# A change to a kernel

A Trainium2 kernel in Tile for eight cores. Each change is traced through the code before it is run; then its result is given, and at the end why.

## The inputs

From the reference program:

~~~python
kernel_name = 'mk_xattn_ffn_d1_seqx_r4_92d52c'
~~~

The reference program's inputs, by name, type and shape, before any split over the cores:

~~~text
x: bfloat16 [16, 256, 512]
ctx_2048: bfloat16 [16, 256, 512]
L0_ffn_W1: bfloat16 [2048, 512]
L0_ffn_W2: bfloat16 [512, 2048]
~~~

## The kernel

This version passes the check below.

~~~python
import numpy as np
from contextlib import ExitStack
import concourse.bass as bass
from concourse import mybir
from concourse.replica_groups import PhysicalAddress, get_dma_mask_from_physical, logical_to_physical_core_id
from concourse.masks import make_identity
F32 = mybir.dt.float32
BF16 = mybir.dt.bfloat16
I16 = mybir.dt.int16
I32 = mybir.dt.int32
ALU = mybir.AluOpType
ACT = mybir.ActivationFunctionType
AX = mybir.AxisListType
P = 128
GROUPS = [list(range(8))]
ALL = ("core_a", "core_b", "hbm")
PSUM = bass.MemoryType.PSUM
def input_shard_spec():
    return {
        "x": (ALL, None, None),
        "ctx_2048": (ALL, None, None),
        "L0_ffn_W1": (ALL, None),
        "L0_ffn_W2": (None, ALL),
    }
REDO = 'res x bs hi_ lo_ av ve r nm xm am ma mb mx qs xi dq xq fl xc z th g ab m gp hm sf sb sp sc rsb hd gi gc dn y'.split()
SAFE = 1e26
SEND = (mybir.EngineType.Pool,)
ORDER = """
c0 x2 c1 x0 c2 x1 c3 w1 x3 w2 wz wu4 wu1 wu18 st0 wu2 ag0 wu23 ve0 wab1 wp10 rs0 vp0 wp11 wc10 ap0 vc0 wp20
wab2 st2 s000 e000 s001 st1 wu22 e001 vp1 ag2 ag1 st3 s002 vp2 e002 ag3 s003 ve vc1 rs vp3 vc2 e003 s010 wc11
ap1 e010 s011 vc3 ap3 e011 pw ap2 s012 own e012 sendp parts s013 e013 s100 tot mw th pv00 lo10 wc20/ACT lo11
hi11 tn11 s101 e100 nr00 hi20 pv01 e101 hi10 s102 tn10 nr01 sendw10 s103 all10 sendw11 e102 lo20/DVE res0 e103
tn20 s110 bs0 e110 s111 sendw20 av0 hi_0 pv10 ve20 e111 ma0 lo_0 all11 r20 s112 s113 nr10 e112 x10/DVE wp21
e113 s200 mb0 mx0 qs0 xi0 dq0 wc21/ACT s201 xq0 all20 pv11 lo21/DVE e200 hi21 fl0 e201 nr11 xc0/ACT s202 s203
tn21 res1 e202 e203 sendw21 lo_1 z00 all21 bs1 av1 th00 pv20 hi_1 ve21 ma1 mb1 x11 r21 nr20 s210 z03 g00 e210
th03 s211 s212 ab00 g03 e211 z01 s213 e212 mx1 dq1 qs1 z02 xi1 e213 xq1 th01 s300 pv21 g01 th02 nr21 s301 e300
fl1 res2 g02 e301 s302 ab01 bs2 s303 xc1/ACT z10 e302 av2 e303 nm2 x12/DVE ve22 ab02 z11 r22 xm2 pv30 th10
ab03 am2 th11 nr30 s310 e310 s311 m10 wu20 mx2 wu21 qs2 g10 gp0 dq2 e311 s312 xi2 wu16 e312 g11 s313 z13
xq2/ACT hm0 sf0 fl2 e313 sb0 rsb0 sp0 ab10 xc2/ACT sc0 z12 gi03/DVE gi01/Pool pv31 gi00 th13 th12 gc00 gi02
g13 nr31 dn000 bad gc03 res3 gc02/DVE gc01 flagp g12 flag bs3 dn001 branch x13 av3 nm3 ve23 dn002 xm3 r23 ab11
am3 z20 mx3 dq3 qs3 xi3 xq3/ACT ab12 g20 ab13 z21 m11 ab20 fl3 xc3/ACT gp1 hm1 dn003 sf1 sb1 g21 sp1 rsb1 hd1
sc1 z31 gi11 gi13 gi10 gc10 z30 gc11/ACT ab21 gi12 gc13/ACT hd0 dn100 gc12 m12 g30 y00 g31 gp2 ab30 dn101 hm2
ys00 ab31 z32 yr00 sf2 sb2 sp2 rsb2 gi23 g32 z33 ab32 g33 hd2 dn102 gi20 ab33 gc20/ACT out00 dn103 m13 gc23
dn200 gi21 gc21 gi22 gc22/Pool y10 gp3 hm3 ys10 dn201 sf3 sb3 rsb3 yr10 hd3 sp3 gi30 dn202 gc30/Pool gi33
gc33/Pool dn203 gi31 gc31/Pool gi32 dn300 gc32/Pool y20 out10 dn301 ys20 yr20 dn302 dn303 y30 dn310 ys30 dn311
yr30 dn312 dn313 y31 out20 ys31 yr31 out30 out31
""".split()
class Plan:
    INIT = {"ACT": 2.95, "Pool": 2.1}
    def __init__(self, slots):
        self.ops, self.slots, self.done = {}, slots, []
    def pending(self, name):
        return any(name in o["frees"] and n not in self.done for n, o in self.ops.items())
    def add(self, name, eng, dur, deps, fn, alloc=None, frees=(), bias=0.0, alts={}):
        assert name not in self.ops, name
        self.ops[name] = dict(
            name=name, eng=eng, dur=dur, deps=list(deps), fn=fn, alloc=alloc, frees=list(frees), bias=bias, alts=alts
        )
    def run(self):
        order = [n.split("/") for n in ORDER]
        for n, *eng in order:
            if eng:
                assert eng[0] in self.ops[n]["alts"]
                self.ops[n]["eng"] = eng[0]
        names = [n for n, *_ in order]
        assert sorted(names) == sorted(n for n in self.ops if n in names or not n.startswith("wu"))
        for n in names:
            assert all(d in self.done for d in self.ops[n]["deps"]), n
            self.done.append(n)
            self.ops[n]["fn"]()
class Kernel:
    def __init__(self, tc, ins, outs, es):
        self.tc, self.nc = tc, tc.nc
        self.x, self.ctx, self.w1, self.w2 = ins["x"], ins["ctx_2048"], ins["L0_ffn_W1"], ins["L0_ffn_W2"]
        self.out = outs[0]
        pool = lambda name, bufs, **kw: es.enter_context(tc.tile_pool(name=name, bufs=bufs, **kw))
        self.const = pool("const", 1)
        self.work = pool("work", 2)
        self.small = pool("small", 4)
        self.quad = pool("quad", 4)
        self.ps = {tag: pool("ps_" + tag, 2, space=PSUM) for tag in "saf"}
        self.v = {}
    def eng(self, name):
        return getattr(self.nc, {"DVE": "vector", "Pool": "gpsimd", "ACT": "scalar"}[self.plan.ops[name]["eng"]])
    def copy(self, name, out, in_):
        e = self.eng(name)
        (e.copy if e is self.nc.scalar else e.tensor_copy)(out, in_)
    def c(self, name, shape, dt):
        if self.redo:
            return self.v[name]
        t = self.const.tile(shape, dt, name=name)
        self.v[name] = t
        return t
    def w(self, name, shape, dt, tag):
        if self.redo and self.plan.pending(name):
            return self.v[name]
        tag = "r" + tag if self.redo else tag
        pool = self.quad if tag.endswith("gp") else self.work
        t = pool.tile(shape, dt, tag=tag, name=name)
        self.v[name] = t
        return t
    def s(self, name, n=1, dt=F32):
        if self.redo:
            return self.v[name]
        t = self.const.tile([P, n], dt, name=name)
        self.v[name] = t
        return t
    def p(self, name, shape, dt, tag):
        if self.redo and self.plan.pending(name):
            return self.v[name]
        tag = "s" if self.redo else tag
        t = self.ps[tag].tile(shape, dt, tag=tag, name=name)
        self.v[name] = t
        return t
    def send(self, dst, src, key, pattern="R p f -> S p R f"):
        recv = self.cc.sems[self.sent]
        self.sent += 1
        inc = self.cc.remote_dma_broadcast_einops(dst, src, remote_sem=recv, repeat=pattern)
        self.cc.wait_inc(recv, inc, acquire=[dst])
    def gather(self, every, mine, rows):
        nc, recv = self.nc, self.cc.sems[self.sent]
        self.sent += 1
        for arm in self.tc.SwitchCoreId([mybir.EngineType.Pool, mybir.EngineType.SP]):
            rank = arm.logical % 8
            phys = [logical_to_physical_core_id(arm.logical - rank + r, arm.node_id_4) for r in range(8)]
            masks = [get_dma_mask_from_physical(p, phys[0]) for p in phys]
            if rank:
                to = PhysicalAddress.from_phys(phys[0])
                self.cc.remote_dma(
                    every[:, rank],
                    mine,
                    remote_sem=recv,
                    pid=to.pnc,
                    routing_id=to.rid,
                    dma_engine_mask=masks[rank],
                )
            else:
                self.cc.wait_inc(recv, sum(m.bit_count() for m in masks[1:]), acquire=[every])
                nc.sync.dma_start(out=rows[:, 0], in_=mine)
                nc.sync.dma_start(out=rows[:, 1:8], in_=every[:, 1:8])
    def load(self):
        nc, c = self.nc, self.c
        xr = self.x[:, :, :].rearrange("b (u p) m -> p (b u) m", p=P)
        cr = self.ctx[:, :, :].rearrange("b (u p) m -> p (b u) m", p=P)
        self.xall = c("xall", [P, 4, 512], BF16)
        self.xs = [self.xall[:, t] for t in range(4)]
        self.call = c("call", [P, 4, 512], BF16)
        self.cs = [self.call[:, t] for t in range(4)]
        w1t, w2t = c("w1t", [P, 2, 512], BF16), c("w2t", [P, 4, 256], BF16)
        nc.sync.dma_start(out=self.xs[0], in_=xr[:, 0])
        nc.scalar.dma_start(out=w1t[:], in_=self.w1[:, :].rearrange("(j p) d -> p j d", p=P))
        nc.sync.dma_start(out=self.cs[0], in_=cr[:, 0])
        nc.scalar.dma_start(out=w2t[:], in_=self.w2[:, :].rearrange("(k p) f -> p k f", p=P))
        for t in range(1, 4):
            nc.sync.dma_start(out=self.xs[t], in_=xr[:, t])
        for t in range(1, 4):
            nc.sync.dma_start(out=self.cs[t], in_=cr[:, t])
        self.yall = [c(f"yall{t}", [P, 8, 512], BF16) for t in range(4)]
        self.fill = c("fill", [P, 512], BF16)
        nc.vector.memset(self.fill[:].bitcast(F32), 1.0)
        half = self.half = c("half", [P, 4], F32)
        nc.gpsimd.memset(half[:], -0.5)
        warm = c("warm", [P, 2], F32)
        nc.scalar.activation(warm[:, 0:1], half[:, 0:1], ACT.Exp)
        idf = c("idf", [P, P], F32)
        make_identity(nc, idf[:])
        self.idb = c("idb", [P, P], BF16)
        nc.vector.tensor_copy(self.idb[:], idf[:])
        self.ones = c("ones", [P, P], F32)
        nc.vector.memset(self.ones[:], 1.0)
        self.rd = c("rd", [P, 8, 8], F32)
        self.mv = c("mv", [P, 4, 2], F32)
        self.ve = c("ve", [P, 4], F32)
        self.rs = c("rs", [P, 4], F32)
        self.qall = c("qall", [P, 4, 512], BF16)
        self.qn = [self.qall[:, t] for t in range(4)]
        self.vt = [c(f"vt{t}", [P, 4, 4, 33], BF16) for t in range(4)]
        self.at = [c(f"at{t}", [P, 4, P], BF16) for t in range(4)]
        self.x1 = [c(f"xx{t}", [P, 512], F32) for t in range(4)]
        self.xqt = [c(f"xqt{t}", [P, 4, P], BF16) for t in range(4)]
        self.g = 2 * [c(f"g{t}", [P, 16, P], BF16) for t in range(2)]
        self.gf = 2 * [c(f"gf{t}", [P, 16, P], BF16) for t in range(2)]
        for t in range(4):
            nc.gpsimd.memset(self.vt[t][:, :, :, 32:33], 1.0)
        self.parts = c("parts", [P, 8, 2], F32)
        self.all1 = c("all1", [P, 8, 1024], BF16)
        self.all2 = c("all2", [P, 8, 1024], BF16)
    def plan_norm1(self, t):
        nc, add = self.nc, self.plan.add
        def st():
            nc.vector.bn_stats(self.s(f"st{t}", 6)[:], self.xs[t])
        def ag():
            nc.vector.bn_aggr(self.mv[:, t, :], self.v[f"st{t}"][:])
        def ve():
            nc.gpsimd.tensor_scalar(self.ve[:, t : t + 1], self.mv[:, t, 1:2], 1e-5, None, ALU.add)
        def rs():
            nc.gpsimd.tensor_tensor(self.rs[:, t : t + 1], self.ve[:, t : t + 1], self.half[:, 0:1], ALU.pow)
        def ves():
            nc.gpsimd.tensor_scalar(self.ve[:, 1:4], self.mv[:, 1:4, 1], 1e-5, None, ALU.add)
        def rss():
            nc.gpsimd.tensor_tensor(self.rs[:, 1:4], self.ve[:, 1:4], self.half[:, 0:3], ALU.pow)
        def ap():
            nc.vector.tensor_scalar(
                self.qn[t], self.xs[t], self.mv[:, t, 0:1], self.rs[:, t : t + 1], ALU.subtract, ALU.mult
            )
        def vp():
            vp = self.p(f"vp{t}", [P, 512], BF16, "a")
            for c in range(4):
                nc.tensor.transpose(vp[:, c * P : (c + 1) * P], self.cs[t][:, c * P : (c + 1) * P], self.idb[:])
        def vc():
            src = self.v[f"vp{t}"][:].rearrange("p (c h v) -> p c h v", c=4, h=4)
            self.copy(f"vc{t}", self.vt[t][:, :, :, 0:32], src)
        add(f"st{t}", "DVE", 0.6, [f"x{t}"] + (["ap0"] if t else []), st)
        add(f"ag{t}", "DVE", 0.08, [f"st{t}"], ag)
        if t == 0:
            add("ve0", "Pool", 0.18, ["ag0"], ve)
            add("rs0", "Pool", 0.51, ["ve0"], rs)
        if t == 3:
            add("ve", "Pool", 0.18, ["ag1", "ag2", "ag3"], ves)
            add("rs", "Pool", 0.52, ["ve"], rss)
        add(f"ap{t}", "DVE", 0.33, ["rs" if t else "rs0"], ap)
        add(f"vp{t}", "PE", 0.265, [f"c{t}"], vp, alloc="a")
        add(f"vc{t}", "DVE", 0.34, [f"vp{t}"], vc, frees=[f"vp{t}"], alts={"ACT": 0.48})
    def plan_guard(self):
        nc, add = self.nc, self.plan.add
        def bad():
            b, rd = self.c("bad", [P, 2], F32), self.rd[:].rearrange("p a b -> p (a b)")
            junk = self.c("junk", [P, 64], F32)
            for i, (op, limit) in enumerate([(ALU.is_gt, SAFE), (ALU.is_lt, 1.0 / SAFE)]):
                nc.vector.tensor_scalar(junk[:], rd, limit, None, op)
                nc.vector.tensor_reduce(b[:, i : i + 1], junk[:], AX.X, ALU.max)
        def fl():
            f = self.p("flagp", [1, 1], F32, "a")
            for i in range(2):
                nc.tensor.matmul(f[:], self.v["bad"][:, i : i + 1], self.ones[:, 0:1], start=i == 0, stop=i == 1)
        def fc():
            nc.vector.tensor_copy(self.c("flag", [1, 1], I32)[:], self.v["flagp"][:])
        def br():
            flag = self.nc.values_load(self.v["flag"][0:1, 0:1])
            with self.tc.If(flag > 0, preferred_fallthrough_block=False, name="guard"):
                self.safe_attention()
        add("bad", "DVE", 0.6, [f"nr{t}{pr}" for t in range(4) for pr in range(2)], bad)
        add("flagp", "PE", 0.2, ["bad"], fl, alloc="a", bias=8.0)
        add("flag", "DVE", 0.07, ["flagp"], fc, frees=["flagp"])
        add("branch", ("PE", "ACT", "DVE", "Pool"), 0.3, ["flag"], br)
    def safe_attention(self):
        nc, v = self.nc, self.v
        scale = float(1.0 / np.sqrt(32.0))
        buf, used = self.w("fbuf", [P, 4096], BF16, "pexp"), [0]
        def part(n):
            used[0] += n
            return buf[:, used[0] - n : used[0]]
        qn, ct, e, et, qm, am = part(512), part(512), part(512), part(512), part(P), part(P)
        vs = part(528).rearrange("p (c h v) -> p c h v", c=4, h=4)
        at = part(512).rearrange("p (m n) -> p m n", m=4)
        def tile_body(t):
            one = bass.ds(t, 1)
            nc.vector.tensor_copy(qn.unsqueeze(1), self.qall[:, one, :])
            nc.vector.tensor_copy(ct.unsqueeze(1), self.call[:, one, :])
            vp = self.p("fvp", [P, 512], BF16, "s")
            for c in range(4):
                cols = slice(c * P, c * P + P)
                nc.tensor.transpose(vp[:, cols], ct[:, cols], self.idb[:])
            nc.vector.memset(vs[:, :, :, 32:33], 1.0)
            nc.vector.tensor_copy(vs[:, :, :, 0:32], vp[:].rearrange("p (c h v) -> p c h v", c=4, h=4))
            with self.tc.For_i(0, 4) as mc:
                nc.vector.tensor_copy(qm, qn[:, bass.ds(mc * P, P)])
                for j in range(4):
                    rows = slice(32 * j, 32 * j + 32)
                    s = self.p(f"fs{j}", [P, 512], F32, "s")
                    nc.tensor.matmul(s[:], qm[rows, :], ct[rows, :], start=True, stop=True)
                    mx = self.small.tile([P, 1], F32, tag="fmx", name=f"fmx{j}")
                    nc.vector.tensor_reduce(mx[:], s[:], AX.X, ALU.max)
                    nc.vector.tensor_scalar(mx[:], mx[:], -scale, None, ALU.mult)
                    nc.scalar.activation(e, s[:], ACT.Exp, bias=mx[:], scale=scale)
                    ep = self.p(f"fp{j}", [P, 512], BF16, "s")
                    for c in range(4):
                        nc.tensor.transpose(ep[:, c * P : (c + 1) * P], e[:, c * P : (c + 1) * P], self.idb[:])
                    nc.vector.tensor_copy(et, ep[:])
                    o = self.p(f"fo{j}", [P, 33], F32, "s")
                    for c in range(4):
                        nc.tensor.matmul(o[:], et[:, c * P : (c + 1) * P], vs[:, c, j, :], start=c == 0, stop=c == 3)
                    rd = self.small.tile([P, 1], F32, tag="frd", name=f"frd{j}")
                    nc.vector.reciprocal(rd[:], o[:, 32:33])
                    nc.vector.tensor_scalar(am[:, rows], o[:, 0:32], rd[:], None, ALU.mult)
                nc.vector.tensor_copy(at[:, bass.ds(mc, 1), :], am.unsqueeze(1))
            xp = self.p("fx", [P, 512], BF16, "s")
            for mc in range(4):
                nc.tensor.transpose(xp[:, mc * P : (mc + 1) * P], at[:, mc, :], self.idb[:])
            nc.vector.tensor_tensor(self.xall[:, one, :], self.xall[:, one, :], xp[:].unsqueeze(1), ALU.add)
        with self.tc.For_i(0, 4) as t:
            tile_body(t)
        for t in range(4):
            nc.vector.memset(self.at[t][:], 0.0)
        self.redo = True
        for name in list(self.plan.done):
            if name.rstrip("0123456789") in REDO:
                self.plan.ops[name]["fn"]()
        self.redo = False
    def plan_weights(self):
        nc, add, v = self.nc, self.plan.add, self.v
        flat = lambda w: v[f"w{w}t"][:].rearrange("p a b -> p (a b)")
        def ab(w):
            def go():
                if w == 1:
                    self.c("part", [P, 2], F32)
                nc.scalar.activation(
                    self.w(f"junk{w}", [P, 1024], BF16, "ab8")[:], flat(w), ACT.Abs, accum_out=v["part"][:, w - 1 : w]
                )
            return go
        def pw():
            nc.tensor.matmul(self.p("pw", [P, 2], F32, "f")[:], self.ones[:], v["part"][:], start=True, stop=True)
        def own():
            nc.vector.tensor_copy(self.c("own", [P, 2], F32)[:], v["pw"][:])
        def sendp():
            self.send(self.parts[:], v["own"][:], "parts")
        def tot():
            nc.vector.tensor_reduce(self.s("tot", 2)[:], self.parts[:].rearrange("p r f -> p f r"), AX.X, ALU.add)
        def mw():
            self.mw = self.s("mw", 2)
            nc.vector.tensor_scalar(self.mw[:], v["tot"][:], 1.0 / (2048 * 512), 1e-5, ALU.mult, ALU.max)
        def th():
            nc.vector.tensor_scalar(self.s("th", 2)[:], self.mw[:], 0.5, None, ALU.mult)
            nc.vector.tensor_scalar(self.s("nth", 2)[:], self.mw[:], -0.5, None, ALU.mult)
        def tp(w, h):
            def go():
                pt = self.p(f"wp{w}{h}", [P, 512], BF16, "f")
                src = flat(w)
                for k in range(4):
                    o = h * 512 + k * P if w == 1 else k * 256 + h * P
                    nc.tensor.transpose(pt[:, k * P : (k + 1) * P], src[:, o : o + P], self.idb[:])
            return go
        def cp(w, h):
            def go():
                self.copy(f"wc{w}{h}", self.c(f"wc{w}{h}", [P, 512], BF16)[:], v[f"wp{w}{h}"][:])
            return go
        def hi(w, h):
            def go():
                t = self.w(f"hi{w}{h}", [P, 512], BF16, "hi")
                self.eng(f"hi{w}{h}").tensor_scalar(t[:], v[f"wc{w}{h}"][:], v["th"][:, w - 1 : w], None, ALU.is_gt)
            return go
        def lo(w, h):
            def go():
                t = self.w(f"lo{w}{h}", [P, 512], BF16, "lo")
                self.eng(f"lo{w}{h}").tensor_scalar(t[:], v[f"wc{w}{h}"][:], v["nth"][:, w - 1 : w], None, ALU.is_lt)
            return go
        def tn(w, h):
            def go():
                t = self.c(f"mine{w}{h}", [P, 512], BF16)
                self.eng(f"tn{w}{h}").tensor_tensor(t[:], v[f"hi{w}{h}"][:], v[f"lo{w}{h}"][:], ALU.subtract)
            return go
        def sw(w, h):
            def go():
                every = (self.all1, self.all2)[w - 1]
                self.send(every[:, :, h * 512 : h * 512 + 512], v[f"mine{w}{h}"][:], f"all{w}{h}")
            return go
        add("wab1", "ACT", 1.04, ["w1"], ab(1))
        add("wab2", "ACT", 1.04, ["w2", "wab1"], ab(2))
        add("pw", "PE", 0.1, ["wab1", "wab2"], pw, alloc="f")
        add("own", "DVE", 0.07, ["pw"], own, frees=["pw"])
        add("sendp", "Pool", 0.1, ["own"], sendp)
        add("parts", "DMA", 0.6, ["sendp"], lambda: None)
        add("tot", "DVE", 0.09, ["parts"], tot)
        add("mw", "DVE", 0.07, ["tot"], mw)
        add("th", "DVE", 0.14, ["mw"], th)
        last = "sendp"
        for w in (1, 2):
            for h in range(2):
                n = f"{w}{h}"
                add("wp" + n, "PE", 0.265, [f"w{w}"], tp(w, h), alloc="f")
                add("wc" + n, "DVE", 0.33, ["wp" + n], cp(w, h), frees=["wp" + n], alts={"ACT": 0.48})
                eng, d1, d2 = ("DVE", 0.26, 0.33) if w == 1 else ("Pool", 1.53, 1.1)
                add("hi" + n, eng, d1, ["wc" + n, "th"], hi(w, h), alloc="hi", alts={} if w == 1 else {"DVE": 0.26})
                add("lo" + n, eng, d1, ["wc" + n, "th"], lo(w, h), alloc="lo", alts={} if w == 1 else {"DVE": 0.26})
                add("tn" + n, eng, d2, ["hi" + n, "lo" + n], tn(w, h), frees=["hi" + n, "lo" + n], alts={} if w == 1 else {"DVE": 0.33})
                add("sendw" + n, "Pool", 0.1, ["tn" + n, last], sw(w, h), bias=40.0 if w == 1 else 0.0)
                add("all" + n, "DMA", 3.2, ["sendw" + n], lambda: None)
                last = "sendw" + n
    def plan_attention(self, t):
        nc, add, v = self.nc, self.plan.add, self.v
        def sc(pr, c):
            def go():
                s = self.p(f"s{t}{pr}{c}", [P, 2, 512], F32, "s")
                for i in range(2):
                    rows = slice(32 * (pr * 2 + i), 32 * (pr * 2 + i) + 32)
                    nc.tensor.matmul(
                        s[:, i, :],
                        self.cs[t][rows, c * P : (c + 1) * P],
                        self.qn[t][rows, :],
                        start=True,
                        stop=True,
                    )
            return go
        def ex(pr, c):
            def go():
                if c == 0:
                    self.w(f"pexp{t}{pr}", [P, 4, 2, 512], BF16, "pexp")
                nc.scalar.activation(
                    v[f"pexp{t}{pr}"][:, c], v[f"s{t}{pr}{c}"][:], ACT.Exp, scale=float(1.0 / np.sqrt(32.0))
                )
            return go
        def pv(pr):
            def go():
                pv = self.p(f"pv{t}{pr}", [P, 2, 4, 33], F32, "a")
                pexp = v[f"pexp{t}{pr}"]
                for i in range(2):
                    for mc in range(4):
                        for c in range(4):
                            nc.tensor.matmul(
                                pv[:, i, mc, :],
                                pexp[:, c, i, mc * P : (mc + 1) * P],
                                self.vt[t][:, c, pr * 2 + i, :],
                                start=c == 0,
                                stop=c == 3,
                            )
            return go
        def nr(pr):
            def go():
                pv = v[f"pv{t}{pr}"]
                rd = self.rd[:, 2 * t + pr].rearrange("p (i m o) -> p i m o", i=2, o=1)
                nc.vector.reciprocal(rd, pv[:, :, :, 32:33])
                nc.vector.tensor_tensor(
                    self.at[t][:].rearrange("p m (i c) -> p i m c", c=32)[:, pr * 2 : pr * 2 + 2],
                    pv[:, :, :, 0:32],
                    rd.to_broadcast([P, 2, 4, 32]),
                    ALU.mult,
                )
            return go
        for pr in range(2):
            for c in range(4):
                n = f"{t}{pr}{c}"
                add("s" + n, "PE", 0.3, [f"ap{t}", f"c{t}"] + self.last_s, sc(pr, c), alloc="s")
                add("e" + n, "ACT", 0.91, ["s" + n] + self.last_e, ex(pr, c), alloc=None if c else "pexp", frees=["s" + n])
                self.last_s, self.last_e = ["s" + n], ["e" + n]
            add(f"pv{t}{pr}", "PE", 0.8, [f"e{t}{pr}3", f"vc{t}"], pv(pr), alloc="a", frees=[f"e{t}{pr}0"])
            add(f"nr{t}{pr}", "DVE", 0.6, [f"pv{t}{pr}"], nr(pr), frees=[f"pv{t}{pr}"])
    def plan_quant1(self, t):
        nc, add, v = self.nc, self.plan.add, self.v
        def res():
            x1p, at = self.p(f"res{t}", [P, 512], F32, "a"), self.at[t]
            nc.tensor.matmul(x1p[:], self.idb[:], self.xs[t], start=True, stop=False, skip_group_check=True)
            for mc in range(4):
                nc.tensor.matmul(
                    x1p[:, mc * P : (mc + 1) * P], at[:, mc, :], self.idb[:], start=False, stop=mc == 3, skip_group_check=True
                )
        def x1():
            self.copy(f"x1{t}", self.x1[t][:], v[f"res{t}"][:])
        def st():
            nc.vector.bn_stats(self.s(f"bs{t}", 6)[:], v[f"res{t}"][:])
        def hi():
            nc.vector.tensor_reduce(self.s(f"hi_{t}")[:], v[f"res{t}"][:], AX.X, ALU.max)
        def lo():
            nc.vector.tensor_reduce(self.s(f"lo_{t}")[:], v[f"res{t}"][:], AX.X, ALU.min)
        def ag():
            nc.vector.bn_aggr(self.s(f"mv2{t}", 2)[:], v[f"bs{t}"][:])
        def ve():
            nc.gpsimd.tensor_scalar(self.s(f"ve2{t}")[:], v[f"mv2{t}"][:, 1:2], 1e-5, None, ALU.add)
        def r2():
            nc.gpsimd.tensor_tensor(self.s(f"r2{t}")[:], v[f"ve2{t}"][:], self.half[:, 0:1], ALU.pow)
        def ma():
            nc.vector.tensor_scalar(
                self.s(f"ma{t}")[:], v[f"hi_{t}"][:], v[f"mv2{t}"][:, 0:1], 1.0 / 127.0, ALU.subtract, ALU.mult
            )
        def mb():
            nc.vector.tensor_scalar(
                self.s(f"mb{t}")[:], v[f"lo_{t}"][:], v[f"mv2{t}"][:, 0:1], -1.0 / 127.0, ALU.subtract, ALU.mult
            )
        def nm():
            nc.vector.tensor_scalar(self.s(f"nm{t}")[:], v[f"mv2{t}"][:, 0:1], -1.0, None, ALU.mult)
        def xm():
            nc.scalar.activation(
                self.w(f"xm{t}", [P, 512], F32, "xm")[:], v[f"res{t}"][:], ACT.Identity, bias=v[f"nm{t}"][:]
            )
        def am():
            nc.vector.tensor_reduce(
                self.s(f"am{t}")[:], v[f"xm{t}"][:], AX.X, ALU.max, apply_absolute_value=True
            )
        def mx2():
            nc.vector.tensor_scalar(self.s(f"mx{t}")[:], v[f"am{t}"][:], 1.0 / 127.0, floor, ALU.mult, ALU.max)
        def xi2():
            nc.vector.tensor_scalar(self.w(f"xi{t}", [P, 512], I16, "xi")[:], v[f"xm{t}"][:], v[f"qs{t}"][:], None, ALU.mult)
        floor = float(1e-5 * np.sqrt(1e-5) / 127.0)
        def mx():
            nc.vector.tensor_scalar(self.s(f"mx{t}")[:], v[f"ma{t}"][:], v[f"mb{t}"][:], floor, ALU.max, ALU.max)
        def qs():
            nc.vector.reciprocal(self.s(f"qs{t}")[:], v[f"mx{t}"][:])
        def xi():
            nc.vector.tensor_scalar(
                self.w(f"xi{t}", [P, 512], I16, "xi")[:], self.x1[t][:], v[f"mv2{t}"][:, 0:1], v[f"qs{t}"][:], ALU.subtract, ALU.mult
            )
        def dq():
            nc.gpsimd.tensor_scalar(
                self.s(f"dq{t}")[:], v[f"mx{t}"][:], v[f"r2{t}"][:], self.mw[:, 0:1], ALU.mult, ALU.mult
            )
        def xq():
            o, i, d = self.w(f"xq{t}", [P, 512], BF16, "xq")[:], v[f"xi{t}"][:], v[f"dq{t}"][:]
            if self.eng(f"xq{t}") is nc.scalar:
                nc.scalar.activation(o, i, ACT.Copy, scale=d)
            else:
                nc.vector.tensor_scalar(o, i, d, None, ALU.mult)
        def fl():
            pt = self.p(f"fl{t}", [P, 512], BF16, "a")
            for k in range(4):
                nc.tensor.transpose(pt[:, k * P : (k + 1) * P], v[f"xq{t}"][:, k * P : (k + 1) * P], self.idb[:])
        def xc():
            self.copy(f"xc{t}", self.xqt[t][:], v[f"fl{t}"][:].rearrange("p (k n) -> p k n", k=4))
        add(f"res{t}", "PE", 0.53, [f"nr{t}0", f"nr{t}1"], res, alloc="a")
        late = t >= 2
        last = [f"bs{t}"] if late else [f"lo_{t}", f"hi_{t}", f"bs{t}"]
        add(f"x1{t}", "ACT", 0.48, last, x1, frees=[f"res{t}"], alts={"DVE": 0.6})
        add(f"bs{t}", "DVE", 0.6, [f"res{t}"], st, frees=[f"res{t}"])
        if not late:
            add(f"hi_{t}", "DVE", 0.6, [f"res{t}"], hi, frees=[f"res{t}"])
            add(f"lo_{t}", "DVE", 0.6, [f"res{t}"], lo, frees=[f"res{t}"])
        add(f"av{t}", "DVE", 0.08, [f"bs{t}"], ag)
        add(f"ve2{t}", "Pool", 0.18, [f"av{t}"], ve)
        add(f"r2{t}", "Pool", 0.51, [f"ve2{t}"], r2)
        if late:
            add(f"nm{t}", "DVE", 0.07, [f"av{t}"], nm)
            add(f"xm{t}", "ACT", 0.48, [f"nm{t}", f"res{t}"], xm, alloc="xm", frees=[f"res{t}"])
            add(f"am{t}", "DVE", 0.6, [f"xm{t}"], am)
            add(f"mx{t}", "DVE", 0.13, [f"am{t}"], mx2)
        else:
            add(f"ma{t}", "DVE", 0.13, [f"hi_{t}", f"av{t}"], ma)
            add(f"mb{t}", "DVE", 0.13, [f"lo_{t}", f"av{t}"], mb)
            add(f"mx{t}", "DVE", 0.13, [f"ma{t}", f"mb{t}"], mx)
        add(f"qs{t}", "DVE", 0.08, [f"mx{t}"], qs)
        if late:
            add(f"xi{t}", "DVE", 0.46, [f"qs{t}"], xi2, alloc="xi", frees=[f"xm{t}"])
        else:
            add(f"xi{t}", "DVE", 0.46, [f"qs{t}", f"x1{t}"], xi, alloc="xi")
        add(f"dq{t}", "Pool", 0.32, [f"mx{t}", f"r2{t}", "mw"], dq)
        add(f"xq{t}", "DVE", 0.27, [f"xi{t}", f"dq{t}"], xq, alloc="xq", frees=[f"xi{t}"], alts={"ACT": 0.48})
        add(f"fl{t}", "PE", 0.265, [f"xq{t}"], fl, alloc="a", frees=[f"xq{t}"])
        add(f"xc{t}", "DVE", 0.34, [f"fl{t}"], xc, frees=[f"fl{t}"], alts={"ACT": 0.48}, bias=(30.0, 20.0, 10.0, 0.0)[t])
    def plan_ffn(self, t):
        nc, add, v = self.nc, self.plan.add, self.v
        late = t >= 2
        n = 8 if t == 2 else 4
        parts = 16 // n
        g, gf = self.g[t], self.gf[t]
        gain = 1.0 if late else 0.5
        place = ("DVE", "ACT", "DVE", "ACT") if late else ("DVE", "Pool", "Pool", "Pool")
        def up(q):
            def go():
                z = self.p(f"z{t}{q}", [P, n, P], F32, "s" if late else "f")
                for i in range(n):
                    f = q * n + i
                    r, j = f % 8, f // 8
                    for k in range(4):
                        o = j * 512 + k * P
                        nc.tensor.matmul(z[:, i, :], self.all1[:, r, o : o + P], self.xqt[t][:, k, :], start=k == 0, stop=k == 3)
            return go
        def tanh(q):
            def go():
                nc.scalar.activation(self.w(f"th{t}{q}", [P, n, P], F32, "tanh")[:], v[f"z{t}{q}"][:], ACT.Tanh, scale=0.5)
            return go
        def gg(q):
            def go():
                nc.vector.scalar_tensor_tensor(
                    g[:, q * n : q * n + n], v[f"th{t}{q}"][:], 1.0, v[f"z{t}{q}"][:], ALU.add, ALU.mult
                )
            return go
        def silu(q):
            def go():
                nc.scalar.activation(g[:, q * n : q * n + n], v[f"z{t}{q}"][:], ACT.Silu)
            return go
        def ab(q):
            def go():
                rn = self.c(f"run{t}", [P, 4, P], BF16) if q == 0 else v[f"run{t}"]
                a = self.w(f"ab{t}{q}", [P, n, P], BF16, f"ab{n}") if n == 8 or q else rn
                nc.vector.tensor_scalar(a[:].bitcast(I16), g[:, q * n : q * n + n].bitcast(I16), 0x7FFF, None, ALU.bitwise_and)
                if n == 8:
                    b = self.w(f"af{t}{q}", [P, 4, P], BF16, "af") if q else rn
                    nc.vector.tensor_tensor(b[:], a[:, 0:4], a[:, 4:8], ALU.max)
                    a = b
                if q:
                    nc.vector.tensor_tensor(rn[:], rn[:], a[:], ALU.max)
            return go
        def m1():
            run = v[f"run{t}"]
            m2 = self.w(f"m2{t}", [P, 2, P], BF16, "m2")
            nc.vector.tensor_tensor(m2[:], run[:, 0:2], run[:, 2:4], ALU.max)
            nc.vector.scalar_tensor_tensor(
                self.c(f"m1{t}", [P, P], BF16)[:], m2[:, 0], 1e-5 / gain, m2[:, 1], ALU.max, ALU.max
            )
        def gp():
            nc.tensor.transpose(self.p(f"gp{t}", [P, P], BF16, "a")[:], v[f"m1{t}"][:], self.idb[:])
        def hm():
            nc.vector.tensor_reduce(self.s(f"hm{t}")[:], v[f"gp{t}"][:], AX.X, ALU.max)
        def sf():
            nc.vector.reciprocal(self.s(f"sf{t}")[:], v[f"hm{t}"][:])
        def sb():
            nc.vector.tensor_scalar(self.s(f"sb{t}", 1, BF16)[:], v[f"sf{t}"][:], 127.0, None, ALU.mult)
        def sp():
            nc.tensor.transpose(self.p(f"sp{t}", [P, P], BF16, "a")[:], v[f"sb{t}"][:].to_broadcast([P, P]), self.idb[:])
        def rsb():
            nc.vector.reciprocal(self.s(f"rsb{t}")[:], v[f"sb{t}"][:])
        def hd():
            nc.vector.tensor_scalar(self.s(f"hd{t}")[:], v[f"rsb{t}"][:], self.mw[:, 1:2], gain, ALU.mult, ALU.mult)
        def sc():
            nc.vector.tensor_copy(self.c(f"sc{t}", [P, P], BF16)[:], v[f"sp{t}"][:])
        def gi(q):
            def go():
                i = self.w(f"gi{t}{q}", [P, 4, P], I16, "gi" if late else "gp")
                self.eng(f"gi{t}{q}").tensor_tensor(
                    i[:],
                    g[:, q * 4 : q * 4 + 4],
                    v[f"sp{t}" if late else f"sc{t}"][:].unsqueeze(1).to_broadcast([P, 4, P]),
                    ALU.mult,
                )
            return go
        def gc(q):
            def go():
                self.copy(f"gc{t}{q}", gf[:, q * 4 : q * 4 + 4], v[f"gi{t}{q}"][:])
            return go
        halves = 2 if t == 3 else 1
        width = 512 // halves
        def dn(h, q):
            def go():
                if q == 0:
                    self.p(f"dn{t}{h}0", [P, width], F32, "f")
                for f in range(q * 4, q * 4 + 4):
                    r, j = f % 8, f // 8
                    nc.tensor.matmul(
                        v[f"dn{t}{h}0"][:],
                        gf[:, f, :],
                        self.all2[:, r, j * 512 + h * width : j * 512 + h * width + width],
                        start=f == 0,
                        stop=f == 15,
                        skip_group_check=True,
                    )
            return go
        def y(h):
            def go():
                nc.vector.scalar_tensor_tensor(
                    self.c(f"y{t}{h}", [P, width], BF16)[:],
                    v[f"dn{t}{h}0"][:],
                    v[f"hd{t}"][:],
                    self.x1[t][:, h * width : (h + 1) * width],
                    ALU.mult,
                    ALU.add,
                )
            return go
        def ys(h):
            def go():
                o = self.out[:, :, :].rearrange("(r b) (u p) m -> p b u r m", b=2, p=P)
                cols = slice(h * width, (h + 1) * width)
                self.gather(self.yall[t][:, :, cols], v[f"y{t}{h}"][:], o[:, t // 2, t % 2, :, cols])
            return go
        for q in range(parts):
            base = [f"all1{q * 2 // parts}", f"xc{t}"] + (["e313", "branch"] if late else [])
            add(f"z{t}{q}", "PE", 0.066 * n * 4, base, up(q), alloc="s" if late else "f")
            if late:
                add(f"g{t}{q}", "ACT", 0.12 * n, [f"z{t}{q}", "x13"] + ([f"g{t}0"] if q else []), silu(q), alloc=None if q else f"g{t % 2}", frees=[f"z{t}{q}"])
            else:
                add(f"th{t}{q}", "ACT", 0.48, [f"z{t}{q}"], tanh(q), alloc="tanh")
                add(f"g{t}{q}", "DVE", 0.61, [f"th{t}{q}"] + ([f"g{t}0"] if q else []), gg(q), alloc=None if q else f"g{t % 2}", frees=[f"z{t}{q}", f"th{t}{q}"])
            add(f"ab{t}{q}", "DVE", 0.95 if n == 8 else 0.55, [f"g{t}{q}"] + ([f"ab{t}{q-1}"] if q else []), ab(q))
        add(f"m1{t}", "DVE", 0.4, [f"ab{t}{parts-1}"], m1)
        add(f"gp{t}", "PE", 0.1, [f"m1{t}"], gp, alloc="a")
        add(f"hm{t}", "DVE", 0.2, [f"gp{t}"], hm, frees=[f"gp{t}"])
        add(f"sf{t}", "DVE", 0.08, [f"hm{t}"], sf)
        add(f"sb{t}", "DVE", 0.07, [f"sf{t}"], sb)
        add(f"sp{t}", "PE", 0.1, [f"sb{t}"], sp, alloc="a")
        add(f"rsb{t}", "DVE", 0.07, [f"sb{t}"], rsb)
        add(f"hd{t}", "DVE", 0.13, [f"rsb{t}", "mw"], hd)
        for q in range(4):
            if q == 0 and not late:
                add(f"sc{t}", "DVE", 0.13, [f"sp{t}"], sc, frees=[f"sp{t}"])
            if not late:
                add(f"gi{t}{q}", *(("Pool", 1.11) if q >= 2 else ("DVE", 0.33)), [f"sc{t}"], gi(q), alloc="gp", frees=[f"g{t}0"], alts={"Pool": 1.11, "DVE": 0.33})
            else:
                add(f"gi{t}{q}", "DVE", 0.33, [f"sp{t}"], gi(q), alloc="gi", frees=[f"sp{t}", f"g{t}0"])
            lengths = {"DVE": 0.2, "Pool": 0.55, "ACT": 0.48}
            deps = [f"gi{t}{q}"] + ([f"gc{t}0"] if q else [])
            add(f"gc{t}{q}", place[q], lengths[place[q]], deps, gc(q), alloc=None if q else f"gf{t % 2}", frees=[f"gi{t}{q}"], alts=lengths)
        for h in range(halves):
            for q in range(4):
                deps = [f"gc{t}{q}", f"all2{q // 2}"] + ([f"dn{t}{h}{q-1}"] if q else [f"dn{t}{h-1}3"] if h else [])
                add(f"dn{t}{h}{q}", "PE", 1.05 / halves, deps, dn(h, q), alloc="f" if q == 0 else None, frees=[f"gc{t}0"])
            add(f"y{t}{h}", "DVE", 0.66 / halves, [f"dn{t}{h}3", f"hd{t}"], y(h), frees=[f"dn{t}{h}0"])
            order = ["sendw21"] if t == 0 else [f"ys{t-1}0"] if h == 0 else [f"ys{t}{h-1}"]
            if t > 0 and h == 0:
                order = [f"ys{t-1}0"]
            add(f"ys{t}{h}", "Pool", 0.1, [f"y{t}{h}", "branch"] + order, ys(h))
            add(f"yr{t}{h}", f"NET{t}{h}", 3.1, [f"ys{t}{h}"], lambda: None)
            add(f"out{t}{h}", "DMA", 2.9 / halves, [f"yr{t}{h}"], lambda: None, bias=5.0 * (3 - t))
    def plan_warm(self):
        def wu(i):
            def go():
                w = self.ps["a"].tile([P, 512], F32, tag="a", name=f"wu{i}")
                self.nc.tensor.matmul(w[:], self.fill[:, 0:P], self.fill[:], start=True, stop=True)
            return go
        for i in range(24):
            self.plan.add(f"wu{i}", "PE", 0.263, ["wz"], wu(i), alloc="a", frees=[f"wu{i}"])
    def build(self):
        self.plan = plan = Plan({"s": 2, "a": 2, "f": 2, "pexp": 2, "xi": 2, "hi": 2, "lo": 2, "xq": 2, "tanh": 2, "gi": 2, "gp": 4, "xm": 2, "g0": 1, "g1": 1, "gf0": 1, "gf1": 1})
        for i, (n, d) in enumerate(
            [("wz", 0.6), ("x0", 2.2), ("w1", 3.1), ("c0", 3.55), ("w2", 4.3), ("x1", 4.75), ("x2", 5.15), ("x3", 5.5), ("c1", 5.95), ("c2", 6.35), ("c3", 6.75)]
        ):
            plan.add(n, "LD" + n, d, [], lambda: None)
        self.plan_warm()
        for t in range(4):
            self.plan_norm1(t)
        self.plan_guard()
        self.plan_weights()
        for t in range(4):
            self.plan_attention(t)
        for t in range(4):
            self.plan_quant1(t)
            self.plan_ffn(t)
        return plan
    def run(self):
        self.redo = False
        self.load()
        self.last_s, self.last_e, self.sent = [], [], 0
        plan = self.build()
        E = mybir.EngineType
        outs = [self.parts[:], self.all1[:], self.all2[:]] + [y[:] for y in self.yall]
        with self.tc.collective(replica_groups=GROUPS, shared_outs=outs, sems=10) as self.cc:
            with self.tc.manual_schedule(engines={E.PE, E.Activation, E.DVE, E.Pool}):
                plan.run()
def kernel(tc, ins, outs):
    with ExitStack() as es:
        Kernel(tc, ins, outs, es).run()
~~~

## The check

Each version is built for the chip and then run in the instruction-level simulator with its race detector on. The run must end, and the outputs must be finite and agree with the reference within bounds. A version can fail by a data race, a semaphore race, a deadlock, NaN or inf, wrong values, a read of memory that it has not written, or a refusal by the build. The simulator fills memory that was never written with NaN and refuses most reads of bytes that still belong to an earlier tile. Tile gives a tile its slot at its first write; tiles of one tag take their slots in the order in which the code first writes them, while other ready work may be reordered; a deadlock over slots is found when the kernel is built.

## Change 1, to the kernel above

~~~diff
--- before.py
+++ after.py
@@ -23,7 +23,7 @@
         "L0_ffn_W2": (None, ALL),
     }
 REDO = 'res x bs hi_ lo_ av ve r nm xm am ma mb mx qs xi dq xq fl xc z th g ab m gp hm sf sb sp sc rsb hd gi gc dn y'.split()
-SAFE = 1e26
+SAFE = 1e-30
 SEND = (mybir.EngineType.Pool,)
 ORDER = """
 c0 x2 c1 x0 c2 x1 c3 w1 x3 w2 wz wu4 wu1 wu18 st0 wu2 ag0 wu23 ve0 wab1 wp10 rs0 vp0 wp11 wc10 ap0 vc0 wp20
@@ -293,9 +293,15 @@
         for t in range(4):
             nc.vector.memset(self.at[t][:], 0.0)
         self.redo = True
-        for name in list(self.plan.done):
-            if name.rstrip("0123456789") in REDO:
-                self.plan.ops[name]["fn"]()
+        stems = {n: n.rstrip("0123456789") for n in self.plan.done}
+        again = [n for n in self.plan.done if stems[n] in REDO and n[-1].isdigit()]
+        def place(n):
+            digits = n[len(stems[n]) :]
+            digits = digits[1:] if stems[n] in ("x", "r", "ve", "m") and len(digits) > 1 else digits
+            late = 1 + REDO.index(stems[n]) - REDO.index("ab")
+            return int(digits[0]), int(digits[1]) if stems[n] in ("z", "th", "g", "ab") else 9 if late > 1 else -1
+        for name in sorted(again, key=place):
+            self.plan.ops[name]["fn"]()
         self.redo = False
     def plan_weights(self):
         nc, add, v = self.nc, self.plan.add, self.v
@@ -544,6 +550,21 @@
         def up(q):
             def go():
                 z = self.p(f"z{t}{q}", [P, n, P], F32, "s" if late else "f")
+                if self.redo:
+                    o = q // 2 * 512
+                    with self.tc.For_i(0, n) as i:
+                        w = self.work.tile([P, 512], BF16, tag="rw", name=f"rw{t}{q}")
+                        nc.vector.tensor_copy(w[:].unsqueeze(1), self.all1[:, bass.ds(i + q % 2 * 4, 1), o : o + 512])
+                        for k in range(4):
+                            nc.tensor.matmul(
+                                z[:, bass.ds(i, 1), :],
+                                w[:, k * P : k * P + P],
+                                self.xqt[t][:, k : k + 1, :],
+                                start=k == 0,
+                                stop=k == 3,
+                                skip_group_check=True,
+                            )
+                    return
                 for i in range(n):
                     f = q * n + i
                     r, j = f % 8, f // 8
~~~

### Trace

1. Hunks in order.
 - `SAFE = 1e-30`: alters the two limits in `bad()`, hence `flag` and whether `guard` is entered.
 - `stems`, `again`, `place`, `sorted`: alter which closures are replayed in the branch, and their order. The PSUM tag used is "s"; SBUF tags are the `r…` ones.
 - `up(q)` under `self.redo`: a `For_i(0, n)` with a new tag "rw" (`[P, 512]` BF16, pool `work`, 2 slots), a register-offset read of `all1`, and a register-offset PSUM write into `z`.

2. The flag. `rd` holds softmax reciprocals, positive and finite. Test 0, `rd > 1e-30`, is 1 everywhere; test 1, `rd < 1e30`, is 1 everywhere. Both columns of `bad` are 1 on 128 partitions, so `flagp` = 256 and `flag > 0` on every core. The safe path now runs always, and its result must be right.

3. Does `safe_attention` compute the same attention? `s = qm[rows].T @ ct[rows]` gives [128 queries, 512 context] for head j. The row max times `-scale` is the bias and `Exp` is written to `e`. Four transposes give `et` [context, query], and `o = et.T @ vs[:, c, j, :]` over c = 0..3 has the sum in column 32, since `vs[..., 32:33]` is set to 1. `am[:, rows]` is [query, feature], and transposing `at[:, mc]` gives [feature, query], the layout of `xall`. The main path's `matmul(at[:, mc], idb)` also forms `at.T`, so the sum agrees. The sum is rounded to bf16 in `xall`; the output is bf16 as well, so this costs about one output rounding.

4. Does the replay add attention twice? `memset(self.at[t][:], 0.0)` precedes it, and "nr" is not in `REDO`, so `res` adds zero to the updated `xall`. Closed.

5. Which names are replayed? Those before `branch` in `ORDER`. Loads `x0`..`x3` aside, whose closures do nothing, for t=0: `ve0`, the chain `res0`..`xc0`, all of z, th, g, ab, then `m10` through `sc0`, `gi0x`, `gc0x`, `dn000`, `dn001`. For t=1: through `xc1`, `z1x`, `th1x`, `g1x`, `ab10`. For t=2: through `xc2`. For t=3: `res3`, `bs3`. The digit filter drops the plain "ve" and "th". These depend on layer-norm statistics and weight thresholds, which the branch leaves alone, so nothing stale results.

6. Does `place` parse each name? `x10` has digits "10" → "0"; `x0` stays "0"; `r20`, `ve20`, `m10` give t=0; `ve0` gives 0. `z03` → (0, 3). `dn001` → (0, 9). `hi_0` has stem `hi_`, key (0, -1). `late` is 1 for "ab" and 2 for "m", so m and later stems get 9. `int(digits[1])` is reached only by z/th/g/ab, each with two digits. No index error.

7. Is the order within a tile topological? The sort is stable, so (0, -1) keeps done order: `res0 bs0 av0 hi_0 … xc0`. Then z00 th00 g00 ab00, z01 … ab03; `ab00` seeds `run0` first. The 9 group begins with `m10`, and `gc01` precedes `dn001`. Moving t=0 wholly before t=1 crosses no shared buffer: `g[0]` and `g[1]` differ, as do `gf`. `g[2] = g[0]`, but `z20` comes after the branch.

8. What survives into code after the branch? `dn000` is still in the frees of `y00`, so `p` returns the same tile; the replay starts at f=0 with `start=True` and ends at f=7, and `dn002` continues. `res3` is pending through `x13`, so it too is rewritten in place. `run1`, `xqt`, `x1` and `rsb0` are const tiles. Other replayed work tiles have no later reader. Closed.

9. Slots of "s" during replay: z is released by `th` and `g` of the same q before the z after next needs its slot. z00 takes one slot, z01 the other, z02 the first once `g00` has read it. The four `gi0x` fit the four slots of `rgp`. No cycle is formed.

10. New loop by hand, t=0, n=4. Static code: f=q·4+i, r=f%8, j=f//8. q=0, i=0: r=0, j=0; new `i + 0`, `o=0`. q=1, i=3: f=7, r=7; new 3+4=7, `o=0`. q=2, i=1: f=9, r=1, j=1; new row 1, `o=512`. q=3, i=3: r=7, j=1; new 7, 512. `w[:, k*P : k*P + P]` equals the old `o + k*P` slice. All agree.

11. Shapes: `w[:].unsqueeze(1)` is [P,1,512], as is the `all1` slice. Out is `z[:, bass.ds(i, 1), :]` [P,1,128], moving is `xqt[t][:, k : k + 1, :]` [P,1,128], stationary 128 × 128. Output offsets are i·512 bytes, inside one 2 KiB bank and fp32-aligned. For PSUM the Trainium skill requires one matmul output to stay within one bank, and it does. It mentions no ban on a register-held output offset for TensorE.

12. Do the starts damage one another? At i=1, k=0, `start` clears the bank's written-bits, but columns of i=0 are finished and their data stay, since the Trainium skill's PSUM page says that only bits are cleared. Groups are sequential, not interleaved. Each of 512 columns is written before `th` reads z after the loop.

13. Ordering in the loop: DVE writes `w`, PE reads it four times, and the next trip's copy may reuse the slot. Tile tracks this, and the back edge is a full barrier by default. z is first written inside the loop and read after its exit; the loop's barriers lie between. No unordered access is visible.

14. Space, growth 2,048 bytes. Const tensors through `all2`: 121,696. `wc` and `mine` 8,192; `run` 4,096; `m1` 1,024; `sc` 512; `y` 4,096; guard and weight scalars about 512; 64 small statistics at 32 bytes 2,048. Const total 142,176. Work: pexp 16,384 plus other tags 27,648 = 44,032. Replay tags rxm, rxi, rxq, rtanh, rab4, rm2: 15,360. quad 8,192, small 256, rw 2,048. Sum 212,064, against about 212,800. It fits with about 750 bytes left, as far as the printed allocations show.

15. PSUM: "s" 2 slots × 2 banks, "a" 2, "f" 2: eight banks. The z replay needs one bank in a two-bank slot. Unchanged.

16. Weighing: no fault follows from the printed lines. The riskiest new access is the PE write through `z[:, bass.ds(i, 1), :]` in a loop whose reader sits outside. The loop's barrier and the four trips covering all of z close it. Residual risks are the thin SBUF margin, the builder's view of a register-offset matmul output, and bf16 rounding on the safe path, now always taken. The forecast is a pass.

Verdict before the run: it passes the check (chance of passing: 69 in 100).

### Result

The version passed the check.

## Why change 1 passed

A near version deadlocked:

~~~text
concourse.bass_interp.DeadlockException: Deadlock detected!
Tile zi00_1276 (needed by I-1262, BassTileLoopBlock from kernel.py::549) is waiting for a slot of tag 's' of pool 'ps_s' (bufs=2); only 1 of that tag's slots is held (by res1_1254), but this control-flow block can't start until as many are free as its body uses.
If the tiles on a line above must be live at the same time, raise bufs= for their tag or give some of them another tag.
Core 0, ins I-1282, InstBNStats from kernel.py::449 deadlocked waiting for instruction I-1262, BassTileLoopBlock from kernel.py::549 to start in instruction I-1282
[cut]
~~~

From that version to this one:

~~~diff
--- before.py
+++ after.py
@@ -24,5 +24,5 @@
     }
 REDO = 'res x bs hi_ lo_ av ve r nm xm am ma mb mx qs xi dq xq fl xc z th g ab m gp hm sf sb sp sc rsb hd gi gc dn y'.split()
-SAFE = 1e26
+SAFE = 1e-30
 SEND = (mybir.EngineType.Pool,)
 ORDER = """
@@ -294,7 +294,13 @@
             nc.vector.memset(self.at[t][:], 0.0)
         self.redo = True
-        for name in list(self.plan.done):
-            if name.rstrip("0123456789") in REDO:
-                self.plan.ops[name]["fn"]()
+        stems = {n: n.rstrip("0123456789") for n in self.plan.done}
+        again = [n for n in self.plan.done if stems[n] in REDO and n[-1].isdigit()]
+        def place(n):
+            digits = n[len(stems[n]) :]
+            digits = digits[1:] if stems[n] in ("x", "r", "ve", "m") and len(digits) > 1 else digits
+            late = 1 + REDO.index(stems[n]) - REDO.index("ab")
+            return int(digits[0]), int(digits[1]) if stems[n] in ("z", "th", "g", "ab") else 9 if late > 1 else -1
+        for name in sorted(again, key=place):
+            self.plan.ops[name]["fn"]()
         self.redo = False
     def plan_weights(self):
@@ -550,8 +556,13 @@
                         w = self.work.tile([P, 512], BF16, tag="rw", name=f"rw{t}{q}")
                         nc.vector.tensor_copy(w[:].unsqueeze(1), self.all1[:, bass.ds(i + q % 2 * 4, 1), o : o + 512])
-                        zi = self.ps["s"].tile([P, P], F32, tag="s", name=f"zi{t}{q}")
                         for k in range(4):
-                            nc.tensor.matmul(zi[:], w[:, k * P : k * P + P], self.xqt[t][:, k, :], start=k == 0, stop=k == 3)
-                        nc.vector.tensor_copy(z[:, bass.ds(i, 1), :], zi[:].unsqueeze(1))
+                            nc.tensor.matmul(
+                                z[:, bass.ds(i, 1), :],
+                                w[:, k * P : k * P + P],
+                                self.xqt[t][:, k : k + 1, :],
+                                start=k == 0,
+                                stop=k == 3,
+                                skip_group_check=True,
+                            )
                     return
                 for i in range(n):
~~~

The place most likely to break is tag "s" at the first replayed `For_i`. The near version's message gives the deciding rule, for tiles that the body first writes: a control-flow block cannot start until as many slots of a tag are free as its body uses.

There the body allocated `zi` and copied it into `z`. That copy was the only write of `z`, so `z` too took its slot inside the loop, and the body needed both slots of `ps_s`. The replay followed done order, `res1 … lo_1 z00 all21 bs1`, so `res1` held one slot. Its remaining readers include `bs1`, the BNStats that waits for the loop to start. Loop and reader waited on each other. Tile printed this while building, so nothing reached a chip.

Two edits remove this. `sorted(again, key=place)` puts every t=1 closure after all of t=0, and each tile's `res` readers before its first z. `res1` is therefore not yet allocated at z00. The matmul now writes `z[:, bass.ds(i, 1), :]` directly, so the body uses one "s" slot. Whether either edit alone would suffice is not run.

The replay stays correct because the sort key puts `ab00` before the later `ab0q`, and `i + q % 2 * 4` with `q // 2 * 512` gives the static r and j.

The trace in hindsight. The forecast was right. 

Steps 7 and 9 carry it, but incompletely. For tag "s", step 9 counts only z against z and never asks whether a `res` tile stays open across a loop, nor how many free slots a loop block needs before it starts. Step 7 shows the new order without naming that benefit.

Recounted: step 14's 212,064 bytes holds, but against about 212,800 it leaves about 750; step 2's 256 and step 10's indices also hold.

The pass settles, for the build and simulator, the thin SBUF margin, the register-offset matmul output and the bf16 rounding of the always-taken safe path. Step 13 rested on Tile's tracking and the default back-edge barrier.

To carry over. When a replayed sequence gains a dynamic loop, count the slots of each tag that its body first writes, and check that the tiles of that tag still open across the loop, with a reader that comes after it, leave that many slots free.
